# A change to a kernel

A Trainium2 kernel in Tile for eight cores. Each change is traced through the code before it is run; then its result is given, and at the end why.

## The inputs

From the reference program:

~~~python
kernel_name = 'mk_audio_tower_d1_tok_audfeat768_r4_2f3e78'
~~~

The reference program's inputs, by name, type and shape, before any split over the cores:

~~~text
x: bfloat16 [4, 750, 192]
L0_tok_gamma: bfloat16 [192]
L0_tok_beta: bfloat16 [192]
L0_tok_w: bfloat16 [192]
L0_tok_b: bfloat16 [1]
L0_attn_Wq: bfloat16 [192, 192]
L0_attn_Wk: bfloat16 [192, 192]
L0_attn_Wv: bfloat16 [192, 192]
L0_attn_Wproj: bfloat16 [192, 192]
L0_ffn_Wg: bfloat16 [192, 8]
L0_ffn_W1: bfloat16 [8, 192, 768]
L0_ffn_b1: bfloat16 [8, 768]
L0_ffn_W2: bfloat16 [8, 768, 192]
L0_ffn_b2: bfloat16 [8, 192]
~~~

## The kernel

This version passes the check below.

~~~python
import contextlib
import numpy as np
import ml_dtypes
import concourse.bass as bass
import concourse.tile as tile
from concourse import mybir
F32 = mybir.dt.float32
BF = mybir.dt.bfloat16
F16 = mybir.dt.float16
U32 = mybir.dt.uint32
OP = mybir.AluOpType
ACTF = mybir.ActivationFunctionType
NB, N, D, KEEP = 4, 750, 192, 525
PT, NCH = 125, 6
NH, HD = 12, 16
C = 528
Q = 264
E, DF, NM = 8, 768, 6
DG = D + 16
class Half:
    def __init__(self, name, j0, n, T, chunks):
        self.name, self.j0, self.n, self.T, self.TP, self.chunks = name, j0, n, T, n // T, chunks
HA = Half("A", 0, 128, 1, (0, 1))
HB = Half("B", 128, 136, 2, (2, 3, 4))
def input_shard_spec():
    return {"x": (("core_a", "core_b"), None, None)}
def _consts():
    bf = ml_dtypes.bfloat16
    fold = np.zeros((128, 128), np.float32)
    for k in range(128):
        for m in range(128):
            if k // 32 == m // 32 and k % 16 == m % 16:
                fold[k, m] = 1
    i2 = np.concatenate([np.eye(64), np.eye(64)], 0).astype(np.float32)
    perm = np.zeros((192, 384), np.float32)
    for h in range(NH):
        base = (h // 4) * 128 + (h % 4) * 32
        for d in range(HD):
            perm[h * 16 + d, base + d] = 1
            if d % 2 == 0:
                perm[h * 16 + d + 1, base + 16 + d] = -1
            else:
                perm[h * 16 + d - 1, base + 16 + d] = 1
    permk = np.zeros((128, 768), np.float32)
    permk[:96, :384] = perm[:96]
    permk[:96, 384:] = perm[96:]
    io8 = np.tile(np.arange(8, dtype=np.float32)[None], (128, 1))
    cb = np.concatenate([permk, fold, i2, io8], 1).astype(bf)
    tab = np.zeros((8, 128, 832), np.float16)
    cs = np.zeros((8, 128, C), np.float32)
    freq = 1.0 / 10000.0 ** (np.arange(8, dtype=np.float32) / 8)
    for pid in range(8):
        h = pid % 2
        pos = np.arange(C) ^ h
        tab[pid, :, :C] = pos
        cols = [np.arange(64), np.tile(np.arange(72), 3), np.tile(np.arange(8), 3)]
        tab[pid, :, C:] = pos[:128, None] <= (2 * np.concatenate(cols) + h)[None, :]
        ang = pos[None, :].astype(np.float32) * freq[:, None].astype(np.float32)
        for s in range(4):
            for d in range(16):
                cs[pid, 32 * s + d] = np.cos(ang[d // 2])
                cs[pid, 32 * s + 16 + d] = np.sin(ang[d // 2])
    return cb, tab, cs
def weave(*plan):
    for gen, k in plan:
        i = 0
        while k is None or i < k:
            if next(gen, "end") == "end":
                break
            i += 1
def run(gen):
    for _ in gen:
        pass
def kernel(tc, ins, outs):
    nc = tc.nc
    out = outs[0]
    cb_np, tab_np, cs_np = _consts()
    d_cb = nc.inline_tensor(cb_np, name="cst_bf")
    d_tab = nc.inline_tensor(tab_np, name="cst_tab")
    d_cs = nc.inline_tensor(cs_np, name="cst_cs")
    MM = nc.tensor.matmul
    st = contextlib.ExitStack()
    with st:
        con = st.enter_context(tc.sbuf_pool(name="con", bufs=1))
        wk = st.enter_context(tc.sbuf_pool(name="wk", bufs=1))
        ps = st.enter_context(tc.psum_pool(name="ps", bufs=1))
        def sbank(p, name):
            return ps.tile([p, 512], F32, name=name, tag="s", bufs=4)
        def bank(p, name, tag):
            return ps.tile([p, 512], F32, name=name, tag=tag, bufs=1)
        everyA = con.tile([HA.TP, 8, D], BF, name="everyA")
        everyB = con.tile([HB.TP, 2, 8, D], BF, name="everyB")
        xg = con.tile([PT, NCH, DG], BF, name="xg")
        x = xg[:, :, 0:D]
        xsrc = ins["x"][0].rearrange("(c p) d -> p c d", p=PT)
        nc.sync.dma_start(out=x[:, 0:3, :], in_=xsrc[:, 0:3, :])
        nc.scalar.dma_start(out=x[:, 3:6, :], in_=xsrc[:, 3:6, :])
        gcol = con.tile([96, 2, 2], BF, name="gcol")
        nc.sync.dma_start(out=gcol[:, 0, :], in_=ins["L0_tok_gamma"][:].rearrange("(k p) -> p k", p=96))
        nc.sync.dma_start(out=gcol[:, 1, :], in_=ins["L0_tok_w"][:].rearrange("(k p) -> p k", p=96))
        wgn = con.tile([96, 2, 8], BF, name="wgn")
        nc.sync.dma_start(out=wgn[:], in_=ins["L0_ffn_Wg"][:, :].rearrange("(k p) e -> p k e", p=96))
        pid = nc.sync.partition_id()
        cb = con.tile([128, cb_np.shape[1]], BF, name="cb")
        wqkv = {}
        for nm in ("Wk", "Wq", "Wv", "Wproj"):
            wqkv[nm] = con.tile([96, 2, D], BF, name=nm)
        def wload(nm):
            nc.sync.dma_start(out=wqkv[nm][:], in_=ins["L0_attn_" + nm][:, :].rearrange("(k p) d -> p k d", p=96))
        wload("Wk")
        nc.sync.dma_start(out=cb[:], in_=d_cb[:, :])
        tab = con.tile([128, 832], F16, name="tab")
        nc.sync.dma_start(out=tab[:], in_=d_tab[bass.ds(pid, 1), :, :].rearrange("a p f -> (a p) f"))
        wload("Wq")
        wload("Wv")
        cs = con.tile([128, C], F32, name="cs")
        nc.sync.dma_start(out=cs[:], in_=d_cs[bass.ds(pid, 1), :, :].rearrange("a p f -> (a p) f"))
        wload("Wproj")
        b2s = con.tile([128, D], BF, name="b2s")
        cwts = {H: con.tile([128, H.n], BF, name="cwt" + H.name) for H in (HA, HB)}
        w2 = con.tile([128, E, NM, D], BF, name="w2")
        w1q = con.tile([128, E, 3, 384], BF, name="w1q")
        b1r = con.tile([E * NM, 128], BF, name="b1r")
        b1t = con.tile([128, E * NM], F32, name="b1t")
        nc.sync.dma_start(out=b1r[:], in_=ins["L0_ffn_b1"][:, :].rearrange("e (m p) -> (e m) p", p=128))
        for g in range(4):
            for e in (2 * g, 2 * g + 1):
                for r in range(2):
                    nc.sync.dma_start(out=w1q[64 * r:64 * r + 64, e, :, :], in_=ins["L0_ffn_W1"][e].rearrange("(k p) f -> p k f", p=64)[:, :, 384 * r:384 * r + 384])
            for e in (2 * g, 2 * g + 1):
                nc.sync.dma_start(out=w2[:, e, :, :], in_=ins["L0_ffn_W2"][e].rearrange("(m p) d -> p m d", p=128))
        perm = cb[:96, 0:768].rearrange("p (k f) -> p k f", k=2)
        fold = cb[:, 768:896]
        i2 = cb[:, 896:960]
        iota8 = cb[:, 960:968]
        iota = tab[:PT, 0:C]
        mask = tab[:, C:C + 64]
        mask34 = tab[:, C + 64:C + 304]
        ident = con.tile([128, 128], BF, name="ident")
        nc.gpsimd.memset(ident[:], 0.0)
        nc.gpsimd.affine_select(out=ident[:], in_=ident[:], pattern=[[1, 128]], compare_op=OP.not_equal,
                                fill=1.0, base=0, channel_multiplier=-1)
        warm = con.tile([1, 8], F32, name="warm")
        nc.vector.memset(warm[:], 0.0)
        nc.scalar.activation(out=warm[:], in_=warm[:], func=ACTF.Erf)
        dummy = con.tile([128, 512], BF, name="dummy")
        nc.vector.memset(dummy[:], 0.0)
        onesb = con.tile([128, 128], BF, name="onesb")
        nc.vector.memset(onesb[:], 1.0)
        mones = con.tile([PT, 1], BF, name="mones")
        nc.vector.memset(mones[:], -1.0)
        mhalf = con.tile([128, NCH], F32, name="mhalf")
        nc.vector.memset(mhalf[:], -0.5)
        identf = con.tile([PT, PT], F32, name="identf")
        nc.gpsimd.tensor_copy(out=identf[:], in_=ident[:PT, :PT])
        rbase = con.tile([PT, NCH], F32, name="rbase")
        nc.gpsimd.iota(rbase[:], pattern=[[PT, NCH]], base=0, channel_multiplier=1, allow_small_or_imprecise_dtypes=True)
        tri = con.tile([PT, NCH, PT], BF, name="tri")
        nc.gpsimd.memset(tri[:], 1.0)
        nc.gpsimd.affine_select(out=tri[:, 0, :], in_=tri[:, 0, :], pattern=[[1, PT]], compare_op=OP.is_gt, fill=0.0, base=0, channel_multiplier=-1)
        vx = con.tile([128, 5, NH, 32], BF, name="vx")
        xn2s = {}
        for H in (HA, HB):
            xn2s[H] = con.tile([H.TP, H.T, 192], BF, name="xn2" + H.name)
        front = tc.manual_schedule(engines={mybir.EngineType.PE, mybir.EngineType.Activation, mybir.EngineType.DVE, mybir.EngineType.Pool})
        front.__enter__()
        pw = bank(128, "pwarm", "z")
        def busy(k):
            for _ in range(k):
                MM(pw[:], lhsT=dummy[:, 0:128], rhs=dummy[:], start=True, stop=True)
        busy(5)
        def heat(p, k, w=512):
            for _ in range(k):
                MM(p[:, 0:w], lhsT=dummy[:, 0:p.shape[0]], rhs=dummy[:, 0:w], start=True, stop=True)
        xt = con.tile([96, 2, N], BF, name="xt")
        gw32 = wk.tile([96, 2], F32, name="gw32")
        gwr = wk.tile([96, 2, 2], BF, name="gwr")
        bst = wk.tile([PT, NCH, 6], F32, name="bst")
        mv = wk.tile([PT, NCH, 2], F32, name="mv")
        for hf in range(2):
            p = [sbank(96, "pxt") for _ in range(2)]
            for c in range(3):
                for io in range(2):
                    MM(p[io][:, PT * c:PT * c + PT], lhsT=x[:, 3 * hf + c, 96 * io:96 * io + 96], rhs=ident[:PT, :PT], start=True, stop=True)
            for io in range(2):
                nc.scalar.copy(out=xt[:, io, 375 * hf:375 * hf + 375], in_=p[io][:, 0:375])
            for c in range(3):
                nc.vector.bn_stats(out=bst[:, 3 * hf + c, :], in_=x[:, 3 * hf + c, :])
            if hf == 0:
                nc.vector.tensor_tensor(out=gw32[:], in0=gcol[:, 0, :], in1=gcol[:, 1, :], op=OP.mult)
                nc.vector.tensor_copy(out=gwr[:, :, 0], in_=gw32[:])
                nc.vector.tensor_tensor(out=gwr[:, :, 1], in0=gw32[:], in1=gwr[:, :, 0], op=OP.subtract)
            busy(2)
        for c in range(NCH):
            nc.vector.bn_aggr(out=mv[:, c, :], in_=bst[:, c, :])
        pd = bank(PT, "pd", "m")
        for c in [NCH] + list(range(NCH)):
            for io in range(2):
                l = xt[:, io, PT * c:PT * c + PT] if c < NCH else onesb[:96, 0:PT]
                MM(pd[:, 2 * c:2 * c + 2], lhsT=l, rhs=gwr[:, io, :], start=(io == 0), stop=(io == 1))
        busy(4)
        ve = wk.tile([PT, NCH], F32, name="ve")
        nc.vector.tensor_scalar(out=ve[:], in0=mv[:, :, 1], scalar1=1e-5, scalar2=None, op0=OP.add)
        rv = wk.tile([PT, NCH], F32, name="rv")
        nc.vector.reciprocal(out=rv[:], in_=ve[:])
        dcp = wk.tile([PT, NCH + 1, 2], F32, name="dcp")
        nc.vector.tensor_copy(out=dcp[:].rearrange("p a b -> p (a b)"), in_=pd[:, 0:14])
        ds = wk.tile([PT, NCH + 1], F32, name="ds")
        nc.vector.tensor_tensor(out=ds[:], in0=dcp[:, :, 0], in1=dcp[:, :, 1], op=OP.add)
        nd = wk.tile([PT, NCH], F32, name="nd")
        nc.vector.scalar_tensor_tensor(out=nd[:], in0=mv[:, :, 0], scalar=ds[:, NCH:NCH + 1], in1=ds[:, 0:NCH], op0=OP.mult, op1=OP.subtract)
        dr = wk.tile([PT, NCH], F32, name="dr")
        nc.vector.scalar_tensor_tensor(out=dr[:], in0=nd[:], scalar=-1.0, in1=rv[:], op0=OP.mult, op1=OP.mult)
        ab = wk.tile([PT, NCH], F32, name="ab")
        nc.vector.scalar_tensor_tensor(out=ab[:], in0=nd[:], scalar=-1.0, in1=nd[:], op0=OP.mult, op1=OP.max)
        key = wk.tile([PT, NCH], F32, name="key")
        nc.vector.tensor_tensor(out=key[:], in0=ab[:], in1=dr[:], op=OP.mult)
        def split(dst, src):
            nc.vector.tensor_copy(out=dst[:, :, 0:8], in_=src)
            nc.vector.tensor_tensor(out=dst[:, :, 8:16], in0=src, in1=dst[:, :, 0:8], op=OP.subtract)
        pg = bank(96, "pg", "Y")
        for k in range(2):
            MM(pg[:, 0:8], lhsT=onesb[:96, 0:96], rhs=wgn[:, k, :], start=(k == 0), stop=(k == 1))
        wgc = wk.tile([96, 2, 8], F32, name="wgc")
        nc.vector.scalar_tensor_tensor(out=wgc[:], in0=pg[:, 0:8].unsqueeze(1).to_broadcast([96, 2, 8]), scalar=-1.0 / D, in1=wgn[:], op0=OP.mult, op1=OP.add)
        wgh = wk.tile([96, 2, 16], BF, name="wgh")
        split(wgh, wgc[:])
        wpt = con.tile([96, 2, DG], BF, name="wpt")
        rstd = wk.tile([PT, NCH], F32, name="rstd")
        nc.gpsimd.tensor_tensor(out=rstd[:], in0=ve[:], in1=mhalf[:PT, :], op=OP.pow)
        nmr = wk.tile([PT, NCH], F32, name="nmr")
        nc.gpsimd.tensor_tensor(out=nmr[:], in0=mv[:, :, 0], in1=rstd[:], op=OP.mult)
        nc.gpsimd.tensor_scalar(out=nmr[:], in0=nmr[:], scalar1=-1.0, scalar2=None, op0=OP.mult)
        nc.gpsimd.memset(vx[:], 1.0)
        nkey = wk.tile([PT, 1], F32, name="nkey")
        nc.vector.tensor_scalar(out=nkey[:], in0=key[:, 0:1], scalar1=-1.0, scalar2=None, op0=OP.mult)
        kps = [sbank(PT, "kps") for _ in range(2)]
        kv = [k[:, 0:3 * PT].rearrange("p (c b) -> p c b", b=PT) for k in kps]
        for c in reversed(range(NCH)):
            MM(kv[c // 3][:, c % 3, :], lhsT=key[:, c:c + 1].to_broadcast([PT, PT]), rhs=identf[:], start=True, stop=True)
        sbc = wk.tile([PT, NCH, PT], F32, name="sbc")
        xn = con.tile([PT, NCH, D], BF, name="xn")
        def norm(c):
            nc.scalar.activation(out=xn[:, c, :], in_=x[:, c, :], func=ACTF.Identity, bias=nmr[:, c:c + 1], scale=rstd[:, c:c + 1])
        norm(0)
        nc.scalar.copy(out=sbc[:, 3:6, :], in_=kv[1])
        nc.scalar.copy(out=sbc[:, 0:3, :], in_=kv[0])
        G = wk.tile([PT, NCH, NCH, PT], BF, name="G")
        acc = wk.tile([PT, NCH], F32, name="acc")
        acc0 = wk.tile([PT, 1], F32, name="acc0")
        nc.scalar.activation(out=G[:, 0, 2:NCH, :], in_=sbc[:, 2:NCH, :], func=ACTF.Sign, bias=nkey[:])
        nc.scalar.activation(out=G[:, 0, 2:NCH, :], in_=G[:, 0, 2:NCH, :], func=ACTF.Relu, accum_out=acc0[:])
        for c in reversed(range(NCH)):
            hi = NCH if c else 2
            if c == 0:
                nc.vector.tensor_tensor(out=rbase[:, 0:1], in0=rbase[:, 0:1], in1=acc0[:], op=OP.add)
            nc.vector.scalar_tensor_tensor(out=G[:, c, c:hi, :], in0=sbc[:, c:hi, :], scalar=key[:, c:c + 1], in1=tri[:, 0:hi - c, :],
                                           op0=OP.is_gt, op1=OP.mult, accum_out=acc[:, c:c + 1])
        for c in range(1, 3):
            norm(c)
        for c in range(3, NCH):
            nc.gpsimd.tensor_scalar(out=xn[:, c, :], in0=x[:, c, :], scalar1=rstd[:, c:c + 1], scalar2=nmr[:, c:c + 1], op0=OP.mult, op1=OP.add)
        nc.gpsimd.memset(b2s[:], 0.0)
        nc.sync.dma_start(out=b2s[0:8, :], in_=ins["L0_ffn_b2"][:, :])
        for H in (HA, HB):
            nc.gpsimd.memset(cwts[H][:], 0.0)
        def stack_w(nm):
            w = wqkv[nm]
            p = [sbank(96, "pw") for _ in range(2)]
            o = con.tile([96, 2, 384], BF, name="st" + nm)
            for io in range(2):
                for k in range(2):
                    MM(p[io][:, 0:384], lhsT=w[:, k, 96 * io:96 * io + 96], rhs=perm[:, k, :], start=(k == 0), stop=(k == 1))
                nc.scalar.copy(out=o[:, io, :], in_=p[io][:, 0:384])
            return o
        def transpose_w(nm, o, tag):
            p = bank(96, "pt" + nm, tag)
            for io in range(2):
                for k in range(2):
                    MM(p[:, 192 * io + 96 * k:192 * io + 96 * k + 96], lhsT=wqkv[nm][:, k, 96 * io:96 * io + 96], rhs=ident[:96, :96], start=True, stop=True)
            nc.scalar.copy(out=o, in_=p[:, 0:384].rearrange("p (a b) -> p a b", a=2))
        wks = stack_w("Wk")
        wqs = stack_w("Wq")
        pr = bank(PT, "pr", "m")
        def count(c, c2, first=False):
            MM(pr[:, c2:c2 + 1], lhsT=G[:, c, c2, :], rhs=mones[:], start=first, stop=False, skip_group_check=True)
        for c in (5, 4, 3, 2):
            for c2 in range(c, NCH):
                count(c, c2, c == 5)
        wvt = con.tile([96, 2, D], BF, name="wvt")
        transpose_w("Wv", wvt[:], "h")
        transpose_w("Wproj", wpt[:, :, 0:D], "Y")
        for c2 in range(2, NCH):
            count(0, c2)
        for c2 in range(1, NCH):
            count(1, c2)
        count(0, 0)
        count(0, 1)
        busy(2)
        rb = wk.tile([PT, NCH], F32, name="rb")
        nc.vector.tensor_tensor(out=rb[:], in0=acc[:], in1=rbase[:], op=OP.add)
        rank = wk.tile([PT, NCH], F32, name="rank")
        nc.vector.tensor_tensor(out=rank[:], in0=pr[:, 0:NCH], in1=rb[:], op=OP.add)
        P = con.tile([PT, NCH, C], BF, name="P")
        for lo, hi in ((0, 256), (256, C)):
            for c in range(NCH):
                nc.vector.tensor_scalar(out=P[:, c, lo:hi], in0=iota[:, lo:hi], scalar1=rank[:, c:c + 1], scalar2=None, op0=OP.is_equal)
        front.__exit__(None, None, None)
        xnt = con.tile([96, 2, C], BF, name="xnt")
        kt = con.tile([128, 3, 640], BF, name="kt")
        nc.gpsimd.memset(kt[:, :, C:640], 0.0)
        qt = con.tile([128, 3, Q], BF, name="qt")
        def permute(H):
            c0, nc_ = 2 * H.j0, 2 * H.n
            if H is HA:
                p = [sbank(96, "px") for _ in range(2)]
                for c, io in [(c, io) for c in range(4) for io in range(2)] + [(4, 0), (5, 0), (4, 1), (5, 1)]:
                    MM(p[io][:, 0:nc_], lhsT=xn[:, c, 96 * io:96 * io + 96], rhs=P[:, c, c0:c0 + nc_], start=(c == 0), stop=(c == NCH - 1))
                nc.scalar.copy(out=xnt[:, 0, c0:c0 + nc_], in_=p[0][:, 0:nc_])
                nc.scalar.copy(out=xnt[:, 1, c0:c0 + nc_], in_=p[1][:, 0:nc_])
                return
            p = [bank(96, "px", "m"), bank(96, "px", "h")]
            for io in range(2):
                for c in range(NCH):
                    MM(p[io][:, 0:nc_], lhsT=xn[:, c, 96 * io:96 * io + 96], rhs=P[:, c, c0:c0 + nc_], start=(c == 0), stop=(c == NCH - 1))
                    if c == 2:
                        yield
                nc.scalar.copy(out=xnt[:, io, c0:c0 + nc_], in_=p[io][:, 0:nc_])
                yield
        def qkv(H):
            c0, nc_, n = 2 * H.j0, 2 * H.n, H.n
            def values():
                pv = bank(128, "pvv", "Y" if H is HA else "z")
                for i, c in enumerate(H.chunks[:2]):
                    for io in range(2):
                        MM(pv[:, D * i:D * i + D], lhsT=xnt[:, io, 128 * c:128 * c + 128], rhs=wvt[:, io, :], start=(io == 0), stop=(io == 1))
                if H is HB:
                    p4 = bank(128, "pv4", "m")
                    for io in range(2):
                        MM(p4[0:16, 0:D], lhsT=xnt[:, io, 512:528], rhs=wvt[:, io, :], start=(io == 0), stop=(io == 1))
                    iv = nc.vector.tensor_copy(out=vx[0:16, 4, :, 0:16], in_=p4[0:16, 0:D].rearrange("p (h d) -> p h d", h=NH))
                    behind(iv, SA["eq"])
                    yield
                for i, c in enumerate(H.chunks[:2]):
                    j = nc.scalar.copy(out=vx[:, c, :, 0:16], in_=pv[:, D * i:D * i + D].rearrange("p (h d) -> p h d", h=NH))
                    if H is HB:
                        behind(j, SB["w32b"])
                if H is HA:
                    yield
            p = sbank(128, "pqa") if H is HA else bank(128, "pqa", "z")
            for j in range(3):
                for io in range(2):
                    MM(p[:, n * j:n * j + n], lhsT=wqs[:, io, 128 * j:128 * j + 128], rhs=xnt[:, io, c0:c0 + nc_:2], start=(io == 0), stop=(io == 1))
            qa = wk.tile([128, 3, n], BF, name="qa", tag="qa", bufs=2)
            iqa = nc.vector.tensor_tensor(out=qa[:], in0=p[:, 0:3 * n].rearrange("p (a b) -> p a b", a=3),
                                    in1=cs[:, c0:c0 + nc_:2].unsqueeze(1).to_broadcast([128, 3, n]), op=OP.mult)
            if H is HB:
                behind(iqa, SA["yn"])
            yield
            for j in range(3):
                p = bank(128, "pk", "Y") if H is HB and j == 0 else sbank(128, "pk")
                for io in range(2):
                    MM(p[:, 0:nc_], lhsT=wks[:, io, 128 * j:128 * j + 128], rhs=xnt[:, io, c0:c0 + nc_], start=(io == 0), stop=(io == 1))
                SB["kt"] = nc.vector.tensor_tensor(out=kt[:, j, c0:c0 + nc_], in0=p[:, 0:nc_], in1=cs[:, c0:c0 + nc_], op=OP.mult)
            yield
            pf = bank(128, "pq", "z")
            MM(pf[:, 0:3 * n], lhsT=fold, rhs=qa[:].rearrange("p a b -> p (a b)"), start=True, stop=True)
            nc.scalar.copy(out=qt[:, :, H.j0:H.j0 + n], in_=pf[:, 0:3 * n].rearrange("p (a b) -> p a b", a=3))
            yield
            yield from values()
            yield
        def router():
            rt = bank(PT, "rt", "h")
            rs.append(rt)
            for k in range(2):
                for ko in range(2):
                    MM(rt[:96, 32 + 16 * k:48 + 16 * k], lhsT=wqkv["Wproj"][:, ko, 96 * k:96 * k + 96], rhs=wgh[:, ko, :], start=(ko == 0), stop=(ko == 1))
            for c in range(NCH):
                for io in range(2):
                    MM(rt[:, 128 + 16 * c:144 + 16 * c], lhsT=xt[:, io, PT * c:PT * c + PT], rhs=wgh[:, io, :], start=(io == 0), stop=(io == 1))
                if c == 1:
                    yield
            yield
        rs = []
        def router_terms():
            pr = rs[0]
            wpg = wk.tile([96, 2, 8], F32, name="wpg")
            nc.vector.reduce_sum(out=wpg[:], in_=pr[:96, 32:64].rearrange("p (k s e) -> p k e s", k=2, s=2), axis=mybir.AxisListType.X)
            split(wpt[:, :, D:DG], wpg[:])
            xwg = wk.tile([PT, NCH, 8], F32, name="xwg")
            nc.vector.reduce_sum(out=xwg[:], in_=pr[:, 128:224].rearrange("p (k s e) -> p k e s", k=NCH, s=2), axis=mybir.AxisListType.X)
            split(xg[:, :, D:DG], xwg[:])
        def behind(inst, first):
            tc.add_manual_dep(inst.ins, first.ins.name, mybir.DependencyInfo(mybir.DependencyClass.NoSync, mybir.DependencyReason.DATA), reason="order")
        def attention(H, S):
            n = H.n
            last = H.chunks[-1]
            todo = [(cs, sp) for cs in ([(0,), (1,)] if H is HA else [(0,), (1,), (2,), (3, 4)]) for sp in range(2)]
            def geo(c):
                q0 = max(H.j0, 64 * c)
                return q0, H.j0 + n - q0, (128 if c < 4 else 16)
            def weights(cs, sps, full):
                slots = [2 * sp + s for sp in sps for s in range(2)]
                p = {s: sbank(128, "psc") for s in slots}
                o = 0
                for c in cs:
                    q0, m, nk = geo(c)
                    for j in range(3):
                        for s in slots:
                            MM(p[s][:, o:o + m], lhsT=kt[32 * s:32 * s + 32, j, 128 * c:128 * c + 128], rhs=qt[32 * s:32 * s + 32, j, q0:q0 + m], start=True, stop=True)
                        o += m
                w32s = []
                for s in slots:
                    w32 = wk.tile([128, o], F32, name="w32", tag="w32", bufs=8)
                    i = nc.scalar.activation(out=w32[:], in_=p[s][:, 0:o], func=ACTF.Erf, scale=0.25)
                    if H is HB and full and s:
                        behind(i, S["w32b"])
                    if s == 1:
                        S["w32"] = i
                    S["w32b"] = i
                    w32s.append(w32)
                return [(cs, w32s[i:i + 2]) for i in range(0, len(slots), 2)]
            def finish(cs, w32s):
                ws = []
                for w32 in w32s:
                    todo_ = []
                    if len(cs) == 2:
                        w = wk.tile([128, 240], BF, name="w", tag="w", bufs=12)
                        todo_.append(nc.vector.scalar_tensor_tensor(out=w[:], in0=w32[:], scalar=1.0, in1=mask34, op0=OP.add, op1=OP.mult))
                        ws.append({3: w[:, 0:216].rearrange("p (a b) -> p a b", a=3), 4: w[:, 216:240].rearrange("p (a b) -> p a b", a=3)})
                    else:
                        c = cs[0]
                        q0, m, nk = geo(c)
                        dg = min(64, m) if 64 * c >= H.j0 else 0
                        w = wk.tile([128, 3, m], BF, name="w", tag="w", bufs=12)
                        v = w32[:].rearrange("p (a b) -> p a b", a=3)
                        if m > dg:
                            eng = nc.gpsimd if w32 is w32s[1] and (H is HA or c == 2) else nc.vector
                            i = eng.tensor_scalar(out=w[:, :, dg:m], in0=v[:, :, dg:m], scalar1=1.0, scalar2=None, op0=OP.add)
                            if eng is nc.vector:
                                todo_.append(i)
                        if dg:
                            todo_.append(nc.vector.scalar_tensor_tensor(out=w[:, :, 0:dg], in0=v[:, :, 0:dg], scalar=1.0,
                                                                        in1=mask.unsqueeze(1).to_broadcast([128, 3, dg]), op0=OP.add, op1=OP.mult))
                        ws.append({c: w[:]})
                    if "after" in S:
                        for i in todo_:
                            behind(i, S["after"])
                return cs, ws
            def av(c, ws):
                if "Y" not in S:
                    S["Y"] = bank(128, "Y", "Y")
                Y = S["Y"]
                q0, m, nk = geo(c)
                for j in range(3):
                    for sl in range(4):
                        MM(Y[32 * sl:32 * sl + 32, j * n + q0 - H.j0:j * n + n], lhsT=vx[:nk, c, 4 * j + sl, :], rhs=ws[sl][c][:nk, j, :],
                           start=(c == 0 and j == 0), stop=(c == last), tile_position=(0, 32 * sl), skip_group_check=True)
            held = []
            kept = []
            def score(keep=False, full=False):
                if todo:
                    cs, sp = todo.pop(0)
                    if full:
                        todo.pop(0)
                    kept.extend(weights(cs, (0, 1) if full else (sp,), full))
                    if not keep:
                        late()
            def late():
                while kept:
                    held.append(finish(*kept.pop(0)))
            def mix():
                if len(held) >= 2:
                    (cs, wa), (_, wb) = held.pop(0), held.pop(0)
                    for c in cs:
                        av(c, wa + wb)
            return score, mix, late
        def chain_begin(H, S):
            T, TP = H.T, H.TP
            h = bank(TP, "hps", "h")
            S["h"] = h
            for t in range(T):
                for c in range(NCH):
                    a = 2 * (H.j0 + t)
                    MM(h[:, DG * t:DG * t + DG], lhsT=P[:, c, a:a + 2 * T * (TP - 1) + 1:2 * T], rhs=xg[:, c, :],
                       start=(t == 0 and c == 0), stop=False, skip_group_check=True)
                yield
        def chain(H, S, heats):
            T, TP, n, nm = H.T, H.TP, H.n, H.name
            Y = S["Y"]
            ysb = wk.tile([128, 3, n], BF, name="ysb" + nm)
            nc.scalar.copy(out=ysb[:].rearrange("p a b -> p (a b)"), in_=Y[:, 0:3 * n])
            yield
            pt = [bank(TP, "pty", "m" if t == 0 else "Y") for t in range(T)]
            heat(pt[0], heats[0])
            for t in range(T):
                for j in range(3):
                    MM(pt[t][:, 128 * j:128 * j + 128], lhsT=ysb[:, j, t::T], rhs=ident[:], start=True, stop=True)
            den = wk.tile([TP, T, NH], F32, name="den" + nm)
            pv = [pt[t][:, 0:384].rearrange("p (h x) -> p h x", x=32) for t in range(T)]
            for t in range(T):
                nc.vector.tensor_scalar(out=den[:, t, :], in0=pv[t][:, :, 16], scalar1=1e-6, scalar2=None, op0=OP.max)
            rec = wk.tile([TP, T, NH], F32, name="rec" + nm)
            nc.vector.reciprocal(out=rec[:], in_=den[:])
            yn = wk.tile([TP, T, D], BF, name="yn" + nm)
            for t in range(T):
                S["yn"] = nc.vector.tensor_tensor(out=yn[:, t, :].rearrange("p (h d) -> p h d", h=NH), in0=pv[t][:, :, 0:16],
                                        in1=rec[:, t, :].unsqueeze(2).to_broadcast([TP, NH, 16]), op=OP.mult)
            yield
            p = bank(96, "pyt", "m")
            heat(p, heats[1])
            for k in range(2):
                for t in range(T):
                    o = n * k + TP * t
                    MM(p[:, o:o + TP], lhsT=yn[:, t, 96 * k:96 * k + 96], rhs=ident[:TP, :TP], start=True, stop=True)
            yt = wk.tile([96, 2, n], BF, name="yt" + nm)
            nc.scalar.copy(out=yt[:].rearrange("p a b -> p (a b)"), in_=p[:, 0:2 * n])
            yield
            h = S["h"]
            for t in range(T):
                for k in range(2):
                    MM(h[:, DG * t:DG * t + DG], lhsT=yt[:, k, TP * t:TP * t + TP], rhs=wpt[:, k, :], start=False, stop=(k == 1), skip_group_check=True)
            bs = wk.tile([TP, T, 6], F32, name="bs" + nm)
            mv2 = wk.tile([TP, T, 2], F32, name="mv2" + nm)
            for t in range(T):
                ibs = nc.vector.bn_stats(out=bs[:, t, :], in_=h[:, DG * t:DG * t + D])
                if H is HA:
                    behind(ibs, SB["kt"])
            for t in range(T):
                nc.vector.bn_aggr(out=mv2[:, t, :], in_=bs[:, t, :])
            ve2 = wk.tile([TP, T], F32, name="ve2" + nm)
            nc.vector.tensor_scalar(out=ve2[:], in0=mv2[:, :, 1], scalar1=1e-5, scalar2=None, op0=OP.add)
            rs2 = wk.tile([TP, T], F32, name="rs2" + nm)
            nc.gpsimd.tensor_tensor(out=rs2[:], in0=ve2[:], in1=mhalf[:TP, 0:T], op=OP.pow)
            hv = h[:, 0:DG * T].rearrange("p (t c) -> p t c", t=T)
            lg = wk.tile([TP, T, 8], F32, name="lg" + nm)
            nc.vector.reduce_sum(out=lg[:], in_=hv[:, :, D:DG].rearrange("p t (s e) -> p t e s", s=2), axis=mybir.AxisListType.X)
            hsb = con.tile([TP, T, D], F32, name="hsb" + nm)
            S["hsb"] = hsb
            nc.scalar.copy(out=hsb[:], in_=hv[:, :, 0:D])
            m8 = wk.tile([TP, T, 8], F32, name="m8" + nm)
            ix = wk.tile([TP, T, 8], U32, name="ix" + nm)
            for t in range(T):
                nc.vector.max(out=m8[:, t, :], in_=lg[:, t, :])
            for t in range(T):
                nc.vector.max_index(out=ix[:, t, :], in_max=m8[:, t, :], in_values=lg[:, t, :])
            df = wk.tile([TP, T], F32, name="df" + nm)
            nc.vector.tensor_tensor(out=df[:], in0=m8[:, :, 0], in1=m8[:, :, 1], op=OP.subtract)
            ixf = wk.tile([TP, T, 2], F32, name="ixf" + nm)
            nc.vector.tensor_copy(out=ixf[:], in_=ix[:, :, 0:2])
            eq = wk.tile([TP, T, 2, 8], F32, name="eq" + nm)
            S["eq"] = nc.vector.tensor_tensor(out=eq[:], in0=ixf[:].unsqueeze(3).to_broadcast([TP, T, 2, 8]),
                                    in1=iota8[:TP, :].unsqueeze(1).unsqueeze(1).to_broadcast([TP, T, 2, 8]), op=OP.is_equal)
            dz = wk.tile([TP, T], F32, name="dz" + nm)
            idz = nc.vector.tensor_tensor(out=dz[:], in0=df[:], in1=rs2[:], op=OP.mult)
            if H is HA:
                yield
            sg = wk.tile([TP, 2, T], F32, name="sg" + nm)
            isg = nc.scalar.activation(out=sg[:, 0, :], in_=dz[:], func=ACTF.Sigmoid)
            if H is HA:
                behind(isg, SB["w32"])
            isg2 = nc.scalar.activation(out=sg[:, 1, :], in_=dz[:], func=ACTF.Sigmoid, scale=-1.0)
            behind(isg2, isg)
            xn2 = xn2s[H]
            for t in range(T):
                ixn = nc.vector.tensor_scalar(out=xn2[:, t, 0:192], in0=hsb[:, t, :], scalar1=mv2[:, t, 0:1], scalar2=rs2[:, t:t + 1], op0=OP.subtract, op1=OP.mult)
                behind(ixn, idz)
            cwa = wk.tile([TP, T, 2, 8], F32, name="cwa" + nm)
            cw = wk.tile([TP, T, 8], BF, name="cw" + nm)
            nc.vector.tensor_tensor(out=cwa[:], in0=eq[:], in1=sg[:].rearrange("p i t -> p t i").unsqueeze(3).to_broadcast([TP, T, 2, 8]), op=OP.mult)
            nc.vector.tensor_tensor(out=cw[:], in0=cwa[:, :, 0, :], in1=cwa[:, :, 1, :], op=OP.add)
            yield
            dg = con.tile([TP, T, E, TP], BF, name="dg" + nm)
            for e0 in range(0, E, 2):
                eng = nc.vector if e0 == 0 else nc.gpsimd
                i = eng.tensor_tensor(out=dg[:, :, e0:e0 + 2, :], in0=cw[:, :, e0:e0 + 2].unsqueeze(3).to_broadcast([TP, T, 2, TP]),
                                  in1=ident[:TP, :TP].unsqueeze(1).unsqueeze(1).to_broadcast([TP, T, 2, TP]), op=OP.mult)
                if e0 == 0:
                    S["dg"] = i
            if True:
                p = bank(128, "pxq", "m" if H is HB else "Y")
                for kh in range(3):
                    for t in range(T):
                        for c in range(2):
                            MM(p[64 * c:64 * c + 64, n * kh + TP * t:n * kh + TP * t + TP], lhsT=xn2[:, t, 64 * kh:64 * kh + 64],
                               rhs=ident[:TP, :TP], start=True, stop=True, tile_position=(0, 64 * c), skip_group_check=True)
                xq = con.tile([128, 3, n], BF, name="xq" + nm)
                S["xq"] = xq
                nc.scalar.copy(out=xq[:].rearrange("p a b -> p (a b)"), in_=p[:, 0:3 * n])
                gb = con.tile([128, E, n], BF, name="gb" + nm)
                S["gb"] = gb
                if H is HA:
                    yield
                for e0, e1, tag in ((0, 3, "Y"), (3, 6, "m"), (6, 8, "Y")) if H is HB else [(e, e + 2, "m") for e in range(0, E, 2)]:
                    p = bank(128, "pgb", tag)
                    for t in range(T):
                        o = p[:, 0:n * (e1 - e0)].rearrange("p (e b) -> p e b", b=n)[:, :, TP * t:TP * t + TP]
                        MM(o, lhsT=onesb[:TP, :], rhs=dg[:, t, e0:e1, :], start=True, stop=True)
                    nc.vector.tensor_copy(out=gb[:, e0:e1, :].rearrange("p e b -> p (e b)"), in_=p[:, 0:n * (e1 - e0)])
                    if e0 == 0 and H is HA:
                        MM(p[:, 256:256 + E * NM], lhsT=b1r[:], rhs=ident[:E * NM, :E * NM], start=True, stop=True, skip_group_check=True)
                        nc.vector.tensor_copy(out=b1t[:], in_=p[:, 256:256 + E * NM])
                    if e1 < E:
                        yield
            p = sbank(8, "pct") if H is HA else bank(8, "pct", "h")
            for t in range(T):
                MM(p[:, TP * t:TP * t + TP], lhsT=cw[:, t, :], rhs=ident[:TP, :TP], start=True, stop=True)
            S["cwt"] = cwts[H]
            nc.vector.tensor_copy(out=cwts[H][0:8, :], in_=p[:, 0:n])
            yield
        def moe(H, S):
            T, TP, n, nm = H.T, H.TP, H.n, H.name
            hsb = S["hsb"]
            hT = {}
            def down(e):
                h = hT[e]
                if e == 0:
                    S["z"] = bank(128, "z", "z")
                    S["zb"] = S["z"][:, n:2 * n] if H is HA else bank(128, "zb", "h")[:, 0:n]
                z, zb = S["z"], S["zb"]
                for g in range(0, NM, 2):
                    for m, d in ((g, 0), (g, 1), (g + 1, 0), (g + 1, 1), (g, 2), (g + 1, 2)):
                        o = 64 * (d if d < 2 else m % 2)
                        zz = z[o:o + 64, 0:n] if d < 2 else zb[o:o + 64, :]
                        MM(zz, lhsT=w2[:, e, m, 64 * d:64 * d + 64], rhs=h[:, m, :], start=(e == 0 and m == 0 and (d < 2 or H is HB)) or (e == 0 and m == 1 and d == 2 and H is HB), stop=False,
                           tile_position=(0, o), skip_group_check=True)
                    if g < 4:
                        yield
            def up_b(e):
                p = [sbank(128, "hp") for _ in range(2)]
                hr = wk.tile([128, NM, n], BF, name="hR", tag="hR", bufs=2)
                h = wk.tile([128, NM, n], BF, name="hG", tag="hG", bufs=6)
                for m in range(3):
                    for k in range(3):
                        for c in range(2):
                            for r in range(2):
                                o = 128 * m + 64 * c
                                MM(p[r][64 * c:64 * c + 64, n * m:n * m + n], lhsT=w1q[64 * r:64 * r + 64, e, k, o:o + 64], rhs=S["xq"][64 * r:64 * r + 64, k, :],
                                   start=(m == 0 and k == 0), stop=(k == 2), tile_position=(64 * r, 64 * c), skip_group_check=True)
                    if m < 2:
                        yield
                nc.scalar.activation(out=hr[:, 3, :], in_=p[1][:, 0:n], func=ACTF.Relu, bias=b1t[:, NM * e + 3:NM * e + 4])
                for m in range(3):
                    nc.scalar.activation(out=hr[:, m, :], in_=p[0][:, n * m:n * m + n], func=ACTF.Relu, bias=b1t[:, NM * e + m:NM * e + m + 1])
                for m in range(1, 3):
                    b = b1t[:, NM * e + 3 + m:NM * e + 4 + m]
                    nc.vector.tensor_scalar(out=hr[:, 3 + m, :], in0=p[1][:, n * m:n * m + n], scalar1=b, scalar2=0.0, op0=OP.add, op1=OP.max)
                for q in range(2):
                    nc.vector.tensor_tensor(out=h[:, 3 * q:3 * q + 3, :], in0=hr[:, 3 * q:3 * q + 3, :], in1=S["gb"][:, e, :].unsqueeze(1).to_broadcast([128, 3, n]), op=OP.mult)
                hT[e] = h
            if H is HB:
                for e in range(0, E, 2):
                    yield from up_b(e)
                    yield
                    yield from up_b(e + 1)
                    yield
                    if e:
                        yield from down(e - 2)
                        yield
                        yield from down(e - 1)
                        yield
                yield from down(E - 2)
                z, zb = S["z"], S["zb"]
                for d in range(3):
                    o = 64 * (d % 2)
                    zz = z[o:o + 64, 0:n] if d < 2 else zb[o:o + 64, :]
                    MM(zz, lhsT=b2s[:, 64 * d:64 * d + 64], rhs=S["cwt"][:], start=False, stop=True, tile_position=(0, o), skip_group_check=True)
                yield "z"
                zs = wk.tile([128, 2, n], BF, name="zs" + nm)
                nc.scalar.copy(out=zs[:, 0, :], in_=z[:, 0:n])
                nc.vector.tensor_copy(out=zs[:, 1, :], in_=zb)
                fin = con.tile([TP, T, D], BF, name="fin" + nm)
                S["fin"] = fin
                for t in range(T):
                    tt = slice(TP * t, TP * t + TP)
                    for i, (lo, hi) in enumerate([(0, 128), (128, D)]):
                        p = bank(TP, "pf", "m" if i == 0 else "Y") if t == 0 else sbank(TP, "pf")
                        for m in range(NM):
                            MM(p[:, lo:hi], lhsT=hT[E - 1][:, m, tt], rhs=w2[:, E - 1, m, lo:hi], start=(m == 0), stop=False, skip_group_check=True)
                        MM(p[:, lo:hi], lhsT=zs[:, i, tt], rhs=i2 if i else ident[:], start=False, stop=True, skip_group_check=True)
                        nc.vector.tensor_tensor(out=fin[:, t, lo:hi], in0=p[:, lo:hi], in1=hsb[:, t, lo:hi], op=OP.add)
                yield
                return
            yield from up_b(0)
            yield
            yield from up_b(1)
            yield
            for e in range(2, E):
                yield from up_b(e)
                yield
                yield from down(e - 2)
                yield
            yield from down(E - 2)
            yield
            if H is HA:
                yield from down(E - 1)
            z, zb = S["z"], S["zb"]
            for d in range(3):
                o = 64 * (d % 2)
                zz = z[o:o + 64, 0:n] if d < 2 else zb[o:o + 64, :]
                MM(zz, lhsT=b2s[:, 64 * d:64 * d + 64], rhs=S["cwt"][:], start=False, stop=True, tile_position=(0, o), skip_group_check=True)
            yield "z"
            zs = wk.tile([128, 2, n], BF, name="zs" + nm)
            nc.scalar.copy(out=zs[:, 0, :], in_=z[:, 0:n])
            nc.vector.tensor_copy(out=zs[:, 1, :], in_=zb)
            yield
            fin = con.tile([TP, T, D], BF, name="fin" + nm)
            S["fin"] = fin
            for t in range(T):
                tt = slice(TP * t, TP * t + TP)
                p = bank(TP, "pf", "mY"[t])
                for i, (lo, hi) in enumerate([(0, 128), (128, D)]):
                    if H is HB:
                        if i == 1:
                            p = bank(TP, "pf", "h") if t else sbank(TP, "pf")
                        for m in range(NM):
                            MM(p[:, lo:hi], lhsT=hT[E - 1][:, m, tt], rhs=w2[:, E - 1, m, lo:hi], start=(m == 0), stop=False, skip_group_check=True)
                    MM(p[:, lo:hi], lhsT=zs[:, i, tt], rhs=i2 if i else ident[:], start=(H is HA and i == 0), stop=True, skip_group_check=True)
                    if H is HB:
                        nc.vector.tensor_tensor(out=fin[:, t, lo:hi], in0=p[:, lo:hi], in1=hsb[:, t, lo:hi], op=OP.add)
                if H is HA:
                    nc.vector.tensor_tensor(out=fin[:, t, :], in0=p[:, 0:D], in1=hsb[:, t, :], op=OP.add)
            yield
        with tc.collective(replica_groups=[list(range(8))], shared_outs=[everyA[:], everyB[:]], sems=5) as cc:
            SA, SB = {}, {}
            middle = tc.manual_schedule(engines={mybir.EngineType.PE})
            middle.__enter__()
            run(permute(HA))
            rg = router()
            next(rg)
            pB, qA, qB = permute(HB), qkv(HA), qkv(HB)
            warmer = []
            def newheat(tag):
                warmer.append(bank(128, "heat", tag))
            def onheat():
                heat(warmer[-1], 1)
            atz = []
            def up_to_z():
                if not atz and next(mA) == "z":
                    atz.append(1)
            def latew():
                SB["after"] = SA["dg"]
                late()
                del SB["after"]
            def go(*gens):
                for g in gens:
                    if callable(g):
                        g()
                    else:
                        next(g, None)
            PA, VA, _ = attention(HA, SA)
            PB, VB, late = attention(HB, SB)
            cA, cB = chain(HA, SA, (0, 0, 0, 0)), chain(HB, SB, (0, 0, 0, 0))
            mA = moe(HA, SA)
            hA, hB = chain_begin(HA, SA), chain_begin(HB, SB)
            steps = {"a": cA, "b": cB, "p": pB, "t": qA, "q": qB, "S": PA, "W": VA, "P": PB, "V": VB, "M": up_to_z, "r": lambda: (next(rg), router_terms()), "g": hA, "h": hB, "n": lambda: newheat("m"), "N": lambda: newheat("Y"), "K": lambda: PB(True), "F": lambda: PB(True, True), "w": latew, "d": onheat}
            for one in ("tttttSrSppSSppWWagaqqaqaFaqhaKhwPqaMMMaVPMMMVPMMMaPMMMVaPMMMMMVb"
                        "MbMMMMMMbMMMbMMMMMMMMMMMMMMMbMMMb"):
                with tc.high_priority(200) if one in "abW" else contextlib.nullcontext():
                    go(steps[one])
            run(cA)
            mb = moe(HB, SB)
            for _ in range(3):
                next(mb)
            with tc.high_priority(200):
                next(cB)
            for _ in range(3):
                next(mb)
            while not atz:
                up_to_z()
            with tc.high_priority(400):
                next(mA)
            for _ in range(6):
                next(mb)
            run(mA)
            run(cB)
            inc = cc.remote_dma_broadcast_einops(everyA[:], SA["fin"][:, 0, :], remote_sem=cc.sems[0], repeat="R p f -> S p R f")
            for _ in range(8):
                next(mb)
            cc.wait_inc(cc.sems[0], inc, acquire=[everyA[:]])
            nc.sync.dma_start(out=out[:, 0:256, :].rearrange("b (p h) d -> p b (h d)", h=2), in_=everyA[:].rearrange("p (b h) d -> p b (h d)", h=2))
            run(mb)
            incs = [cc.remote_dma_broadcast_einops(everyB[:, t, :, lo:hi], SB["fin"][:, t, lo:hi], remote_sem=cc.sems[1 + i], repeat="R p f -> S p R f")
                    for i, (t, lo, hi) in enumerate([(0, 0, 128), (0, 128, D), (1, 0, 128), (1, 128, D)])]
            middle.__exit__(None, None, None)
            for i in range(2):
                cc.wait_inc(cc.sems[1 + i], incs[i], acquire=[everyB[:, 0]])
            src = lambda t: everyB[0:67, t].rearrange("p (b h) d -> p b (h d)", h=2)
            dst = out[:, 256:524, :].rearrange("b (p t h) d -> t p b (h d)", t=2, h=2)
            nc.sync.dma_start(out=dst[0], in_=src(0))
            nc.gpsimd.dma_start(out=out[:, 524, :].unsqueeze(0), in_=everyB[67:68, 0, 0:8:2, :])
            for i in range(2, 4):
                cc.wait_inc(cc.sems[1 + i], incs[i], acquire=[everyB[:, 1]])
            nc.scalar.dma_start(out=dst[1], in_=src(1))
~~~

## The check

Each version is built for the chip and then run in the instruction-level simulator with its race detector on. The run must end, and the outputs must be finite and agree with the reference within bounds. A version can fail by a data race, a semaphore race, a deadlock, NaN or inf, wrong values, a read of memory that it has not written, or a refusal by the build. The simulator fills memory that was never written with NaN and refuses most reads of bytes that still belong to an earlier tile. Tile gives a tile its slot at its first write; tiles of one tag take their slots in the order in which the code first writes them, while other ready work may be reordered; a deadlock over slots is found when the kernel is built.

## Change 1, to the kernel above

~~~diff
--- before.py
+++ after.py
@@ -584,6 +584,9 @@
                         for c in range(2):
                             MM(p[64 * c:64 * c + 64, n * kh + TP * t:n * kh + TP * t + TP], lhsT=xn2[:, t, 64 * kh:64 * kh + 64],
                                rhs=ident[:TP, :TP], start=True, stop=True, tile_position=(0, 64 * c), skip_group_check=True)
+                if H is HA:
+                    MM(p[:, 384:384 + E * NM], lhsT=b1r[:], rhs=ident[:E * NM, :E * NM], start=True, stop=True, skip_group_check=True)
+                    nc.vector.tensor_copy(out=b1t[:], in_=p[:, 384:384 + E * NM])
                 xq = con.tile([128, 3, n], BF, name="xq" + nm)
                 S["xq"] = xq
                 nc.scalar.copy(out=xq[:].rearrange("p a b -> p (a b)"), in_=p[:, 0:3 * n])
@@ -597,9 +600,6 @@
                         o = p[:, 0:n * (e1 - e0)].rearrange("p (e b) -> p e b", b=n)[:, :, TP * t:TP * t + TP]
                         MM(o, lhsT=onesb[:TP, :], rhs=dg[:, t, e0:e1, :], start=True, stop=True)
                     nc.vector.tensor_copy(out=gb[:, e0:e1, :].rearrange("p e b -> p (e b)"), in_=p[:, 0:n * (e1 - e0)])
-                    if e0 == 0 and H is HA:
-                        MM(p[:, 256:256 + E * NM], lhsT=b1r[:], rhs=ident[:E * NM, :E * NM], start=True, stop=True, skip_group_check=True)
-                        nc.vector.tensor_copy(out=b1t[:], in_=p[:, 256:256 + E * NM])
                     if e1 < E:
                         yield
             p = sbank(8, "pct") if H is HA else bank(8, "pct", "h")
@@ -754,8 +754,8 @@
             mA = moe(HA, SA)
             hA, hB = chain_begin(HA, SA), chain_begin(HB, SB)
             steps = {"a": cA, "b": cB, "p": pB, "t": qA, "q": qB, "S": PA, "W": VA, "P": PB, "V": VB, "M": up_to_z, "r": lambda: (next(rg), router_terms()), "g": hA, "h": hB, "n": lambda: newheat("m"), "N": lambda: newheat("Y"), "K": lambda: PB(True), "F": lambda: PB(True, True), "w": latew, "d": onheat}
-            for one in ("tttttSrSppSSppWWagaqqaqaFaqhaKhwPqaMMMaVPMMMVPMMMaPMMMVaPMMMMMVb"
-                        "MbMMMMMMbMMMbMMMMMMMMMMMMMMMbMMMb"):
+            for one in ("tttttSrSppSSppWWagaqqaqaFaqhaKhwPqaMMMaVPMMMVPMMMaMMMVaPMMMPMMMVMMMV"
+                        "baMbMMMMMMbMMMbMMMMMMMMMMMMMMMbMMMb"):
                 with tc.high_priority(200) if one in "abW" else contextlib.nullcontext():
                     go(steps[one])
             run(cA)
~~~

### Trace

1. Hunk 1, `chain`: adds, for HA only, an identity matmul of `b1r` into `p[:, 384:432]` of tile `pxq` (tag "Y") and a DVE copy to `b1t`. Hunk 2 removes the same pair from the first `pgb` tile (tag "m", columns 256:304). Hunk 3 rewrites the schedule string's tail: it moves P and V, adds M steps, and adds an `a` after the first `b`.

2. Shapes. HA has n=128, T=1, so `pxq` fills columns 0:384; 384+48=432 fits in 512 fp32, one bank. lhsT `b1r` is [48,128] and rhs `ident[:48,:48]`, giving [128,48], the width of `b1t`. Both are BF16 in SBUF, the output is PSUM fp32, and the reader is VectorE: all legal.

3. Does `start=True` at column 384 damage columns 0:384? The Trainium skill's PSUM page states that it clears the bank's written-bits and not its data. Every `pxq` matmul is itself start=True with stop=True, and none follows in that tile to accumulate, so the transposed values survive.

4. Can the ScalarE copy `xq` (columns 0:384) and the DVE copy `b1t` (384:432) collide in one bank? Both now read one tile from two engines, which could not happen in the old place. Tile tracks overlap by bank and serializes two engines in one PSUM tensor; it generates the semaphores. `up_b` already has ScalarE and DVE reading `p[1]` in that way. Closed by that tracking.

5. Is `b1t` written before it is read? HA's `chain` yields after ysb, yn, yt, dz, cw, xq, three gb pairs, then pct: ten. The sixth `a` is in `qha` and emits the bias copy; the first M comes after the seventh `a`. `b1r` is loaded in the preamble, before the expert weights, so PE waits on nothing later.

6. Tag "Y" after the sixth `a`: the next claimant is HB's `S["Y"]` at the first HB V, after the eighth `a`. The two `pxq` readers depend only on that tile's matmuls and, by the same-bank ordering, one on the other, so the slot frees. HA's gb tiles all use "m".

7. P and V by hand. HB's `todo` has eight entries. F takes two (chunk 0), K one, `w` finishes three; the first P brings held to 4. V pops chunk 0 (2 left); P, V pops chunk 1 (1 left); P makes 2; `MMMaMMMV` pops chunk 2 (0 left). Then P gives 1, P gives 2, V pops (3,4), and the last V finds nothing: `if len(held) >= 2`. All eight entries and four pairs are used before the first `b` reads `S["Y"]`.

8. M steps: three per `up_b` and three per `down`. New tail: up0, up1, up2, down0, up3, down1, up4, so each P and V falls on a boundary. gb: seventh `a` gives experts 0,1 before up0; eighth gives 2,3 before up2; ninth gives 4,5 before up4; tenth gives 6,7 and `cwt`. No expert is read early.

9. Do the tag "s" slots deadlock? P allocates two banks with no `up_b` half open, and their Erf readers need nothing later in PE order. The `pct` bank at the tenth `a` also falls after down0 is complete. `hG` holds at most three HA tiles, of 6 slots; `w` holds at most 8 of 12.

10. Does the extra `a` run off the end? `go` uses `next(g, None)`; the eleventh merely exhausts cA, and `run(cA)` then does nothing.

11. M total: 21 before the first `b`, plus 28, gives 49. HA needs 24 (ups) + 21 (down0 to down6) + 3 (down7 to "z") = 48. Would the 49th step past "z"? `if not atz and next(mA) == "z"` short-circuits, so it is idle. `while not atz` is skipped, and the later `next(mA)` emits `zs` as before.

12. cB has six `b` steps in the string, matching three opening yields, cw, and two gb yields. `next(cB)` is the seventh (pct), which exists. HB's `xq` and gb 0:3 come at the fifth `b`, before `moe(HB)` starts. HB's "z" bank is first written in its down(0), after HA's `zs` is emitted.

13. Collective code and its semaphores are untouched. The riskiest new access is the two-engine read of `pxq`, closed by Tile's same-bank ordering. Bias order, gb order, held pairs and generator counts all close, so the forecast is a pass.

Verdict before the run: it passes the check (chance of passing: 90 in 100).

### Result

The version passed the check.

## Why change 1 passed

A near version read memory that it had not written, or went out of bounds:

~~~text
concourse.bass_interp.WorkerFailure: Worker process crashed during simulation: 1 (exit code 1), 2 (exit code 1), 3 (exit code 1), 4 (exit code 1), 5 (exit code 1), 6 (exit code 1), 7 (exit code 1), 8 (exit code 1)
Worker 1 raised RuntimeError: Attempt to read data for sbuf tensor b1t_135 (id: 24) accessed memory that's uninitialized
(The other workers' errors are in this exception's `raised`, and on stderr.)
~~~

From that version to this one:

~~~diff
--- before.py
+++ after.py
@@ -585,4 +585,7 @@
                             MM(p[64 * c:64 * c + 64, n * kh + TP * t:n * kh + TP * t + TP], lhsT=xn2[:, t, 64 * kh:64 * kh + 64],
                                rhs=ident[:TP, :TP], start=True, stop=True, tile_position=(0, 64 * c), skip_group_check=True)
+                if H is HA:
+                    MM(p[:, 384:384 + E * NM], lhsT=b1r[:], rhs=ident[:E * NM, :E * NM], start=True, stop=True, skip_group_check=True)
+                    nc.vector.tensor_copy(out=b1t[:], in_=p[:, 384:384 + E * NM])
                 xq = con.tile([128, 3, n], BF, name="xq" + nm)
                 S["xq"] = xq
@@ -597,7 +600,4 @@
                         o = p[:, 0:n * (e1 - e0)].rearrange("p (e b) -> p e b", b=n)[:, :, TP * t:TP * t + TP]
                         MM(o, lhsT=onesb[:TP, :], rhs=dg[:, t, e0:e1, :], start=True, stop=True)
-                    if e0 == 0 and H is HA:
-                        MM(p[:, 256:256 + E * NM], lhsT=b1r[:], rhs=ident[:E * NM, :E * NM], start=True, stop=True, skip_group_check=True)
-                        nc.vector.tensor_copy(out=b1t[:], in_=p[:, 256:256 + E * NM])
                     nc.vector.tensor_copy(out=gb[:, e0:e1, :].rearrange("p e b -> p (e b)"), in_=p[:, 0:n * (e1 - e0)])
                     if e1 < E:
@@ -755,6 +755,6 @@
             hA, hB = chain_begin(HA, SA), chain_begin(HB, SB)
             steps = {"a": cA, "b": cB, "p": pB, "t": qA, "q": qB, "S": PA, "W": VA, "P": PB, "V": VB, "M": up_to_z, "r": lambda: (next(rg), router_terms()), "g": hA, "h": hB, "n": lambda: newheat("m"), "N": lambda: newheat("Y"), "K": lambda: PB(True), "F": lambda: PB(True, True), "w": latew, "d": onheat}
-            for one in ("tttttSrSppSSppWWagaqqaqaFaqhaKhwPqMMMaVPMMMVPMMMaMMMVaPMMMPMMMVMMMVb"
-                        "aMbMMMMMMbMMMbMMMMMMMMMMMMMMMbMMMb"):
+            for one in ("tttttSrSppSSppWWagaqqaqaFaqhaKhwPqaMMMaVPMMMVPMMMaMMMVaPMMMPMMMVMMMV"
+                        "baMbMMMMMMbMMMbMMMMMMMMMMMMMMMbMMMb"):
                 with tc.high_priority(200) if one in "abW" else contextlib.nullcontext():
                     go(steps[one])
~~~

The easiest place to break was the first `up_b(0)` of half A. Its third step reads `bias=b1t[...]` on ScalarE, and `S["gb"][:, e, :]` on VectorE. Both must have been written earlier in the code, because Tile orders a read only behind writes already traced.

`chain` for A has its bias copy in the sixth `a`, beside `pxq`, and its first `gb` pair (experts 0 and 1) in the seventh. The string now reads `wPqaMMMa`, so the seventh `a` stands before the first M. Both buffers are therefore written in time.

The near version had `wPqMMMa`: only six `a` came before the first three M. Its bias copy stood in the `e0 == 0` trip of the `gb` loop, which is the seventh `a`. The third M thus read `b1t` before any write, and the message names `b1t_135` as uninitialized.

Either edit alone would put the bias write first; only the added `a` also puts `gb` for experts 0 and 1 ahead of `up_b(0)`. A version with the bias moved but no added `a` would likely have failed on `gb` (not run). The rule comes from the code order and the message.

The ScalarE and VectorE reads of the `pxq` bank are kept apart by Tile's same-bank ordering.

On a chip. No chip run of this version is shown, and a pass in the simulator leaves that open.

The trace in hindsight. The forecast was right. Step 5 decided it: the bias copy sits in the sixth `a` and the first M follows the seventh. Step 8 closed the companion risk, `gb` before each expert. Recounted: ten yields in `chain` for A, 21 M before the first `b` plus 28 after, "z" on the 48th, and eight `todo` entries making four pairs. The pass settles, for the simulator, the doubts about slots in step 9 and about the shared `pxq` bank in step 4. No step rested on left-out lines.

To carry over. When a schedule string of generator steps is rearranged, count which step of the producer writes each buffer and check that it precedes the consumer's first reading step, for every buffer that step reads (here both `b1t` and `gb`).
